# DLRM forward pass: embedding lookup, pairwise dot products, top MLP

A Trainium2 kernel in raw Bass, and a series of changes to it. Each change is traced through the code, then its result is given.

The kernel works through 2048 samples in four chunks of 512, each cut into four tiles. Twenty cold tables are fetched by indirect gathers on GpSimd into two slots of `rows` and transposed by PE. Six hot tables are split into a high and a low part and looked up by one-hot matmuls. Both kinds meet in `X` with the dense vector; PE forms the dot products of all vector pairs, ScalarE and VectorE move them through `G` and `Zt`, and the MLP of the previous chunk is interleaved with the current chunk's work. Every engine has its own stream, and counted semaphores alone order the streams against each other, with the first and last chunk traced separately around a loop.

## The inputs

The reference program's inputs, by name, type and shape:

~~~text
r_dense_proj: float32 [2048, 128]
ids: int32 [2048, 26]
tbl_0: float32 [125000, 128]
tbl_1: float32 [1250, 128]
tbl_2: float32 [12500, 128]
tbl_3: float32 [1000, 128]
tbl_4: float32 [1250, 128]
tbl_5: float32 [12500, 128]
tbl_6: float32 [12500, 128]
tbl_7: float32 [12500, 128]
tbl_8: float32 [1000, 128]
tbl_9: float32 [1250, 128]
tbl_10: float32 [1000, 128]
tbl_11: float32 [12500, 128]
tbl_12: float32 [1000, 128]
tbl_13: float32 [1250, 128]
tbl_14: float32 [1000, 128]
tbl_15: float32 [1000, 128]
tbl_16: float32 [1250, 128]
tbl_17: float32 [12500, 128]
tbl_18: float32 [1250, 128]
tbl_19: float32 [12500, 128]
tbl_20: float32 [1250, 128]
tbl_21: float32 [1000, 128]
tbl_22: float32 [12500, 128]
tbl_23: float32 [1250, 128]
tbl_24: float32 [1250, 128]
tbl_25: float32 [1250, 128]
W_top1: float32 [607, 512]
b_top1: float32 [512]
W_top2: float32 [512, 256]
b_top2: float32 [256]
W_top3: float32 [256, 1]
~~~

## The kernel

This version passes the check below.

~~~python
from contextlib import ExitStack
import concourse.bass as bass
from concourse import mybir
F32 = mybir.dt.float32
F32R = mybir.dt.float32r
I32 = mybir.dt.int32
ACT = mybir.ActivationFunctionType
ALU = mybir.AluOpType
P = 128
BATCH, D = 2048, 128
NT = 26
NV = NT + 1
HOT = (3, 8, 10, 12, 14, 15)
COLD = tuple(t for t in range(NT) if t not in HOT)
ROWS_HOT = 1000
KT = 8
KP = ROWS_HOT // KT
NH, NC = len(HOT), len(COLD)
CHUNK, TILES, PAIR = 512, 4, 256
CHUNKS = BATCH // CHUNK
GB = 4
TB = NC // GB
J = 4
GROUPS = CHUNK // J
GT = GROUPS // TILES
GG = 4
STEPS = GT // GG
NPAIR = NV * (NV - 1) // 2
ZK = 3
ZP = NPAIR // ZK
H1, H2 = 512, 256
M1, M2 = H1 // P, H2 // P
TRI = [range(m, min(m + 4, NV)) for m in range(1, NV, 4)]
NTRI = len(TRI)
NS = 32
HALF = KT // 2
HALVES = 2 * NH
SLOTS = (0,) + tuple(1 + t for t in HOT) + tuple(1 + t for t in COLD)
def pair_rows():
    rows = []
    for m in range(1, NV):
        for n in range(m):
            a, b = sorted((SLOTS[n], SLOTS[m]))
            rows.append(D + a * NV - a * (a + 1) // 2 + b - a - 1)
    return rows
def hot_half(s):
    return 3 * (s // 4) + s % 4 if s % 4 < 3 else None
MLP_AT = {1: ("z", 0), 2: ("z", 1), 3: ("z", 2), 5: ("h1", 0), 7: ("h1", 1), 9: ("h1", 2),
          11: ("h1", 3), 13: ("h2", 0), 14: ("h2", 1), 15: ("y", 0)}
MLP_ITEMS = list(MLP_AT.values())
def dlrm_kernel(nc, idx, ids_rows, dense_t, hot_tables, cold_tables, w1_pairs, w1_dense, b1, w2, b2, w3, out):
    ctx = ExitStack()
    with ctx:
        def sb(name, shape, dt=F32):
            return ctx.enter_context(nc.sbuf_tensor(name, shape, dt))
        def sem(name):
            return ctx.enter_context(nc.semaphore(name))
        ident = sb("ident", [P, P])
        row_no_i = sb("row_no_i", [P, KT], I32)
        row_no = sb("row_no", [P, KT])
        idx_sb = sb("idx_sb", [P, TILES, NC], I32)
        ids_b = sb("ids_b", [P, NH, PAIR], I32)
        tab_hi = sb("tab_hi", [P, NH, KT, D], F32R)
        tab_lo = sb("tab_lo", [P, NH, KT, D], F32R)
        onehot = sb("onehot", [P, 2, HALF, PAIR], F32R)
        rows = sb("rows", [P, 2, NC, D])
        X = sb("X", [P, TILES, P * NS])
        G = sb("G", [P, NV, GROUPS])
        Zt = sb("Zt", [P, J, NPAIR])
        dense_x = sb("dense_x", [P, CHUNK])
        dense_m = sb("dense_m", [P, CHUNK])
        z_hi = sb("z_hi", [P, ZK + 1, PAIR], F32R)
        z_lo = sb("z_lo", [P, ZK + 1, PAIR], F32R)
        w1_hi = sb("w1_hi", [P, ZK + 1, H1], F32R)
        w1_lo = sb("w1_lo", [P, ZK + 1, H1], F32R)
        w2_sb = sb("w2_sb", [P, M1, H2])
        w3_sb = sb("w3_sb", [P, M2])
        b1_sb = sb("b1_sb", [P, M1])
        b2_sb = sb("b2_sb", [P, M2])
        h1 = sb("h1", [P, M1, PAIR])
        h2 = sb("h2", [P, M2, PAIR])
        y_sb = sb("y_sb", [1, CHUNK])
        def hot_raw(q):
            return X[:, 2 + q // 3, (q % 3) * KT * D:(q % 3 + 1) * KT * D]
        g_flat = G[:, :, :].rearrange("p m g -> p (m g)")
        w1_raw = g_flat[:, 0:(ZK + 2) * H1].rearrange("p (k n) -> p k n", k=ZK + 2)
        ps_ids = ctx.enter_context(nc.psum_tensor("ps_ids", [P, 2, PAIR], F32))
        ps_hot = ctx.enter_context(nc.psum_tensor("ps_hot", [P, 512], F32))
        ps_xt = ctx.enter_context(nc.psum_tensor("ps_xt", [P, 2, GB * P], F32))
        ps_g = ctx.enter_context(nc.psum_tensor("ps_g", [P, 2, 512], F32))
        ps_m = ctx.enter_context(nc.psum_tensor("ps_m", [P, 2, 512], F32))
        idx_loaded = [sem(f"idx_loaded_{t}") for t in range(TILES)]
        gathered = [[sem(f"gathered_{r}_{b}") for b in range(TB)] for r in range(2)]
        ids_loaded = [sem(f"ids_loaded_{h}") for h in range(2)]
        ids_used = sem("ids_used")
        hot_loaded = [sem(f"hot_loaded_{q}") for q in range(NH)]
        slots_free = sem("slots_free")
        w1_loaded = sem("w1_loaded")
        small_loaded = sem("small_loaded")
        dense_x_loaded = sem("dense_x_loaded")
        dense_m_loaded = sem("dense_m_loaded")
        ident_zero = sem("ident_zero")
        ident_ready = sem("ident_ready")
        pad_ready = sem("pad_ready")
        iota_ready = sem("iota_ready")
        row_no_ready = sem("row_no_ready")
        hot_hi_ready = sem("hot_hi_ready")
        hot_ready = sem("hot_ready")
        wd_ready = sem("wd_ready")
        w_hi_ready = sem("w_hi_ready")
        w_ready = sem("w_ready")
        onehot_ready = sem("onehot_ready")
        onehot_used = sem("onehot_used")
        hot_in_x = sem("hot_in_x")
        dense_in_x = sem("dense_in_x")
        xt_done = sem("xt_done")
        xt_in_x = sem("xt_in_x")
        gram_done = sem("gram_done")
        gram_in_g = sem("gram_in_g")
        tri_done = sem("tri_done")
        zt_ready = sem("zt_ready")
        z_done = sem("z_done")
        z_hi_ready = sem("z_hi_ready")
        z_ready = sem("z_ready")
        zd_ready = sem("zd_ready")
        h1_done = sem("h1_done")
        h1_ready = sem("h1_ready")
        h2_done = sem("h2_done")
        h2_ready = sem("h2_ready")
        y_done = sem("y_done")
        y_ready = sem("y_ready")
        y_free = [sem(f"y_free_{u}") for u in range(2)]
        stored = [sem(f"stored_{u}") for u in range(2)]
        block = ctx.enter_context(nc.Block())
        @block.sync
        def _(sp):
            def load_ids(pair, h):
                sp.dma_start(ids_b[0:KP, 3 * h:3 * h + 3, :],
                             ids_rows[bass.ds(pair, 1), 3 * h:3 * h + 3, :].broadcast_to([KP, 3, PAIR])
                             ).then_inc(ids_loaded[h], 16)
            def store(chunk, u):
                sp.dma_start(out[bass.ds(chunk * CHUNK + u * PAIR, PAIR), :].rearrange("s o -> o s"),
                             y_sb[0:1, u * PAIR:(u + 1) * PAIR]).then_inc(stored[u], 16)
            def load_idx(k, t):
                sp.dma_start(idx_sb[:, t, :], idx[:, bass.ds(k, 1), :].rearrange("p o q -> p (o q)")
                             ).then_inc(idx_loaded[t], 16)
            for t in range(TILES):
                load_idx(t, t)
            for q in range(NH):
                sp.dma_start(hot_raw(q)[0:KP, :], hot_tables[q].rearrange("(p k) d -> p (k d)", k=KT)
                             ).then_inc(hot_loaded[q], 16)
                if q < 2:
                    load_ids(0, q)
            sp.dma_start(dense_x[:, :], dense_t[:, 0:CHUNK]).then_inc(dense_x_loaded, 16)
            sp.dma_start(w1_raw[0:ZP, 0:ZK, :], w1_pairs.rearrange("(k p) n -> p k n", p=ZP)).then_inc(w1_loaded, 16)
            sp.dma_start(w1_raw[:, ZK:ZK + 2, :], w1_dense.rearrange("(k p) n -> p k n", p=P)).then_inc(w1_loaded, 16)
            sp.dma_start(w2_sb[:, :, :], w2.rearrange("(k p) n -> p k n", p=P)).then_inc(small_loaded, 16)
            sp.dma_start(w3_sb[:, :], w3.rearrange("(k p) o -> p (k o)", p=P), allow_slow_non_contiguous=True).then_inc(small_loaded, 16)
            sp.dma_start(b1_sb[:, :], b1.rearrange("(k p) -> p k", p=P), allow_slow_non_contiguous=True).then_inc(small_loaded, 16)
            sp.dma_start(b2_sb[:, :], b2.rearrange("(k p) -> p k", p=P), allow_slow_non_contiguous=True).then_inc(small_loaded, 16)
            for u in range(2):
                sp.sem_inc(y_free[u], 1)
            for h in range(2):
                sp.wait_ge(ids_used, 3 * h + 3)
                load_ids(1, h)
            def next_idx(c, t):
                sp.wait_ge(xt_done, TB * (TILES * c + t + 1))
                load_idx(TILES * (c + 1) + t, t)
            def chunk(c, first, last):
                if not last:
                    next_idx(c, 0)
                    sp.wait_ge(dense_in_x, 4 * c + 4)
                    sp.dma_start(dense_x[:, :], dense_t[:, bass.ds((c + 1) * CHUNK, CHUNK)]).then_inc(dense_x_loaded, 16)
                    for h in range(2):
                        sp.wait_ge(ids_used, NH * (2 * c + 1) + 3 * h + 3)
                        load_ids(2 * c + 2, h)
                    next_idx(c, 1)
                if not first:
                    sp.wait_ge(y_ready, 2 * c - 1)
                    store(c - 1, 0)
                    sp.wait_ge(stored[0], 16 * c)
                    sp.sem_inc(y_free[0], 1)
                if not last:
                    next_idx(c, 2)
                    for h in range(2):
                        sp.wait_ge(ids_used, NH * (2 * c + 2) + 3 * h + 3)
                        load_ids(2 * c + 3, h)
                    next_idx(c, 3)
                if not first:
                    sp.wait_ge(zd_ready, 2 * c)
                sp.dma_start(dense_m[:, :], dense_t[:, bass.ds(c * CHUNK, CHUNK)]).then_inc(dense_m_loaded, 16)
                if not first:
                    sp.wait_ge(y_ready, 2 * c)
                    store(c - 1, 1)
                    sp.wait_ge(stored[1], 16 * c)
                    sp.sem_inc(y_free[1], 1)
            chunk(0, True, False)
            with sp.Fori(1, CHUNKS - 1) as c:
                chunk(c, False, False)
            chunk(CHUNKS - 1, False, True)
            for u in range(2):
                sp.wait_ge(y_ready, 2 * CHUNKS - 1 + u)
                store(CHUNKS - 1, u)
            for u in range(2):
                sp.wait_ge(stored[u], 16 * CHUNKS)
        @block.gpsimd
        def _(pool):
            pool.iota(row_no_i[:, :], pattern=[[1, KT]], base=0, channel_multiplier=KT).then_inc(iota_ready, 1)
            def gather_tile(c, t, first):
                k = TILES * c + t
                r = t % 2
                for q in range(NC):
                    if q % GB == 0 and not (first and t < 2):
                        pool.wait_ge(xt_done, TB * (k - 2) + q // GB + 1)
                    if q == 0:
                        pool.wait_ge(idx_loaded[t], 16 * (c + 1))
                    if q % GB == 0 and not first:
                        pool.sem_inc(slots_free, 1)
                    pool.indirect_dma_start(rows[:, r, q, :], None, cold_tables[q],
                                            bass.IndirectOffsetOnAxis(ap=idx_sb[:, t, q:q + 1], axis=0)
                                            ).then_inc(gathered[r][q // GB], 16)
            def chunk(c, first, last):
                for t in range(TILES):
                    if first and t == 0:
                        gather_tile(c, t, first)
                        pool.memset(ident[:, :], 0.0).then_inc(ident_zero, 1)
                        pool.wait_ge(ident_zero, 1)
                        pool.affine_select(out=ident[:, :], in_=ident[:, :], compare_op=ALU.not_equal, fill=1.0,
                                           base=0, pattern=[[-1, P]], channel_multiplier=1).then_inc(ident_ready, 1)
                    else:
                        gather_tile(c, t, first)
            chunk(0, True, False)
            with pool.Fori(1, CHUNKS - 1) as c:
                chunk(c, False, False)
            chunk(CHUNKS - 1, False, True)
        @block.tensor
        def _(pe):
            def hot_step(pair, half):
                q, part = half // 2, half % 2
                n = NH * pair + q
                pe.wait_ge(onehot_ready, HALVES * pair + half + 1)
                if part == 0:
                    pe.wait_ge(hot_in_x, n)
                for k in range(HALF):
                    for w in (tab_hi, tab_lo):
                        last = nc.tensor.matmul(ps_hot[:, 0:PAIR], w[0:KP, q, part * HALF + k, :],
                                                onehot[0:KP, part, k, :],
                                                start=(part == 0 and k == 0 and w is tab_hi),
                                                stop=(part == 1 and k == HALF - 1 and w is tab_lo))
                last.then_inc(onehot_used, 1)
            def turn_step(c, t, b, first_use):
                bank = (TB * t + b) % 2
                done = TB * (TILES * c + t) + b
                pe.wait_ge(gathered[t % 2][b], 16 * GB * (2 * c + t // 2 + 1))
                if not first_use:
                    pe.wait_ge(xt_in_x, done - 1)
                for i in range(GB):
                    last = nc.tensor.transpose(ps_xt[:, bank, i * P:(i + 1) * P], rows[:, t % 2, GB * b + i, :],
                                               ident[:, :])
                last.then_inc(xt_done, 1)
            def gram_step(c, t, b, first_use):
                k = TILES * c + t
                bank = b % 2
                if b == 0:
                    pe.wait_ge(hot_in_x, NH * (2 * c + t // 2 + 1))
                    pe.wait_ge(dense_in_x, 2 * (2 * c + t // 2 + 1))
                    pe.wait_ge(xt_in_x, TB * (k + 1))
                if not first_use:
                    pe.wait_ge(gram_in_g, STEPS * k + b - 1)
                for i in range(GG):
                    at = (GG * b + i) * J * NS
                    four = X[:, t, at:at + J * NS]
                    last = nc.tensor.matmul(ps_g[:, bank, i * J * NV:(i + 1) * J * NV], four,
                                            four.rearrange("p (j n) -> p j n", n=NS)[:, :, 0:NV], start=True, stop=True)
                last.then_inc(gram_done, 1)
            def triangle(c, first):
                pe.wait_ge(gram_in_g, STEPS * TILES * (c + 1))
                for i, ms in enumerate(TRI):
                    if i >= 2:
                        pe.wait_ge(zt_ready, NTRI * c + i - 1)
                    elif not first:
                        if i == 0:
                            pe.wait_ge(h2_ready, M2 * 2 * c)
                        else:
                            pe.wait_ge(y_ready, 2 * c)
                    for o, m in enumerate(ms):
                        last = nc.tensor.transpose(ps_m[:, i % 2, o * P:(o + 1) * P], G[:, m, :], ident[:, :])
                    last.then_inc(tri_done, 1)
            def three_passes(acc, w_hi, w_lo, x_hi, x_lo, rows_k, start, stop):
                nc.tensor.matmul(acc, w_hi(rows_k), x_hi(rows_k), start=start, stop=False)
                nc.tensor.matmul(acc, w_hi(rows_k), x_lo(rows_k), start=False, stop=False)
                return nc.tensor.matmul(acc, w_lo(rows_k), x_hi(rows_k), start=False, stop=stop)
            def mlp_item(c, u, what, i):
                U = 2 * (c - 1) + u
                n = MLP_ITEMS.index((what, i))
                bank = n % 2
                if what == "z":
                    pe.wait_ge(zt_ready, NTRI * c)
                    if i == 0 and u == 1:
                        pe.wait_ge(h2_ready, M2 * U)
                    elif i == 1 and u == 1:
                        pe.wait_ge(y_ready, U)
                    elif i == 2:
                        pe.wait_ge(z_ready, ZK * U + 1)
                    for jj in range(2):
                        last = nc.tensor.transpose(ps_m[0:ZP, bank, jj * P:(jj + 1) * P],
                                                   Zt[:, 2 * u + jj, i * ZP:(i + 1) * ZP], ident[:, :])
                    last.then_inc(z_done, 1)
                elif what == "h1":
                    pe.wait_ge(z_ready, ZK * U + ZK)
                    pe.wait_ge(zd_ready, U + 1)
                    if i >= 2:
                        pe.wait_ge(h1_ready, M1 * U + i - 1)
                    cols = slice(i * P, (i + 1) * P)
                    for k in (ZK, 0, 1, 2):
                        kp = P if k == ZK else ZP
                        last = three_passes(ps_m[:, bank, 0:PAIR],
                                            lambda r: w1_hi[0:r, k, cols], lambda r: w1_lo[0:r, k, cols],
                                            lambda r: z_hi[0:r, k, :], lambda r: z_lo[0:r, k, :],
                                            kp, k == ZK, k == ZK - 1)
                    last.then_inc(h1_done, 1)
                elif what == "h2":
                    pe.wait_ge(h1_ready, M1 * U + M1)
                    cols = slice(i * P, (i + 1) * P)
                    for k in range(M1):
                        last = nc.tensor.matmul(ps_m[:, bank, 0:PAIR], w2_sb[:, k, cols], h1[:, k, :],
                                                start=(k == 0), stop=(k == M1 - 1))
                    last.then_inc(h2_done, 1)
                else:
                    pe.wait_ge(h2_ready, M2 * U + M2)
                    for k in range(M2):
                        last = nc.tensor.matmul(ps_m[0:1, bank, 0:PAIR], w3_sb[:, k:k + 1], h2[:, k, :],
                                                start=(k == 0), stop=(k == M2 - 1))
                    last.then_inc(y_done, 1)
            def chunk(c, first, last):
                for t in range(TILES):
                    for b in range(STEPS):
                        s = STEPS * (t % 2) + b
                        gram_step(c, t, b, first and t == 0 and b < 2)
                        turn = b - (STEPS - TB)
                        if turn >= 0 and not (last and t == TILES - 1):
                            if t == TILES - 1:
                                turn_step(c + 1, 0, turn, False)
                            else:
                                turn_step(c, t + 1, turn, False)
                        if hot_half(s) is not None and not (last and t >= 2):
                            hot_step(2 * c + 1 + t // 2, hot_half(s))
                        if not first and s in MLP_AT:
                            mlp_item(c, t // 2, *MLP_AT[s])
                triangle(c, first)
            for half in range(HALVES):
                if half % 2 == 0:
                    pe.wait_ge(hot_ready, half // 2 + 1)
                hot_step(0, half)
            pe.wait_ge(ident_ready, 1)
            for b in range(TB):
                turn_step(0, 0, b, b < 2)
            pe.wait_ge(pad_ready, 1)
            chunk(0, True, False)
            pe.wait_ge(w_ready, 1)
            pe.wait_ge(small_loaded, 64)
            with pe.Fori(1, CHUNKS - 1) as c:
                chunk(c, False, False)
            chunk(CHUNKS - 1, False, True)
            for u in range(2):
                for what, i in MLP_ITEMS:
                    mlp_item(CHUNKS, u, what, i)
        @block.scalar
        def _(act):
            def pair_in_x(c, h):
                return X[:, 2 * h:2 * h + 2, :].rearrange("p t (s n) -> p t s n", n=NS)
            def hot_evac(c, h, pair, q):
                act.wait_ge(onehot_used, HALVES * pair + 2 * q + 2)
                if q == 0:
                    act.wait_ge(dense_x_loaded, 16 * (c + 1))
                    for t in range(2):
                        nc.scalar.copy(
                            pair_in_x(c, h)[:, t, :, 0].rearrange("p (g j) -> p g j", j=J),
                            dense_x[:, :].rearrange("p (j g) -> p g j", j=J)[:, GT * (2 * h + t):GT * (2 * h + t + 1), :])\
                          .then_inc(dense_in_x, 1)
                nc.scalar.copy(pair_in_x(c, h)[:, :, :, 1 + q],
                               ps_hot[:, 0:PAIR].rearrange("p (t s) -> p t s", t=2)).then_inc(hot_in_x, 1)
            def turn_evac(c, t, b):
                act.wait_ge(xt_done, TB * (TILES * c + t) + b + 1)
                n0 = 1 + NH + GB * b
                nc.scalar.copy(X[:, t, :].rearrange("p (s n) -> p s n", n=NS)[:, :, n0:n0 + GB],
                               ps_xt[:, (TB * t + b) % 2, :].rearrange("p (n s) -> p s n", n=GB)).then_inc(xt_in_x, 1)
            def gram_evac(c, t, b):
                k = TILES * c + t
                act.wait_ge(gram_done, STEPS * k + b + 1)
                g0 = GT * t + GG * b
                for j in range(J):
                    q = slice(32 * j, 32 * j + 32)
                    last = nc.scalar.copy(
                        G[q, :, g0:g0 + GG],
                        ps_g[q, b % 2, 0:GG * J * NV].rearrange("p (i m) -> p m i", i=GG)[:, NV * j:NV * (j + 1), :])
                last.then_inc(gram_in_g, 1)
            def mlp_item(c, u, what, i):
                U = 2 * (c - 1) + u
                bank = MLP_ITEMS.index((what, i)) % 2
                if what == "z":
                    act.wait_ge(z_done, ZK * U + i + 1)
                    if i == 0:
                        act.wait_ge(dense_m_loaded, 16 * c)
                        nc.scalar.copy(z_hi[:, ZK, :], dense_m[:, u * PAIR:(u + 1) * PAIR]).then_inc(z_hi_ready, 1)
                    nc.scalar.copy(z_hi[0:ZP, i, :], ps_m[0:ZP, bank, 0:PAIR]).then_inc(z_hi_ready, 1)
                elif what == "h1":
                    act.wait_ge(h1_done, M1 * U + i + 1)
                    nc.scalar.activation(h1[:, i, :], ps_m[:, bank, 0:PAIR], ACT.Relu, bias=b1_sb[:, i:i + 1]
                                         ).then_inc(h1_ready, 1)
                elif what == "h2":
                    act.wait_ge(h2_done, M2 * U + i + 1)
                    nc.scalar.activation(h2[:, i, :], ps_m[:, bank, 0:PAIR], ACT.Relu, bias=b2_sb[:, i:i + 1]
                                         ).then_inc(h2_ready, 1)
            def chunk(c, first, last):
                if not first:
                    act.wait_ge(tri_done, NTRI * c)
                for t in range(TILES):
                    for b in range(STEPS):
                        s = STEPS * (t % 2) + b
                        gram_evac(c, t, b)
                        turn = b - (STEPS - TB)
                        if turn >= 0 and not (last and t == TILES - 1):
                            if t == TILES - 1:
                                turn_evac(c + 1, 0, turn)
                            else:
                                turn_evac(c, t + 1, turn)
                        half = hot_half(s)
                        if half is not None and half % 2 == 1 and not (last and t >= 2):
                            if t >= 2:
                                hot_evac(c + 1, 0, 2 * c + 2, half // 2)
                            else:
                                hot_evac(c, 1, 2 * c + 1, half // 2)
                        if not first and s in MLP_AT:
                            mlp_item(c, t // 2, *MLP_AT[s])
            for q in range(NH):
                act.wait_ge(hot_loaded[q], 16)
                nc.scalar.copy(tab_hi[0:KP, q, :, :].rearrange("p k d -> p (k d)"), hot_raw(q)[0:KP, :]
                               ).then_inc(hot_hi_ready, 1)
            for q in range(NH):
                hot_evac(0, 0, 0, q)
            act.wait_ge(w1_loaded, 32)
            nc.scalar.copy(w1_hi[0:ZP, 0:ZK, :], w1_raw[0:ZP, 0:ZK, :]).then_inc(w_hi_ready, 1)
            act.wait_ge(wd_ready, 1)
            nc.scalar.copy(w1_hi[:, ZK, :], w1_raw[:, ZK, :]).then_inc(w_hi_ready, 1)
            act.wait_ge(small_loaded, 64)
            for b in range(TB):
                turn_evac(0, 0, b)
            act.wait_ge(w_ready, 1)
            chunk(0, True, False)
            with act.Fori(1, CHUNKS - 1) as c:
                chunk(c, False, False)
            chunk(CHUNKS - 1, False, True)
            for u in range(2):
                for what, i in MLP_ITEMS:
                    mlp_item(CHUNKS, u, what, i)
        @block.vector
        def _(dve):
            def make_onehot(pair, half):
                q, part = half // 2, half % 2
                done = HALVES * pair + half
                if part == 0:
                    h = q // 3
                    dve.wait_ge(ids_loaded[h], 16 * (pair + 1))
                    nc.vector.tensor_copy(ps_ids[0:KP, q % 2, :], ids_b[0:KP, q, :]).then_inc(ids_used, 1)
                    dve.wait_ge(ids_used, NH * pair + q + 1)
                if not (isinstance(pair, int) and done < 2):
                    dve.wait_ge(onehot_used, done - 1)
                for k in range(HALF):
                    kk = part * HALF + k
                    last = nc.vector.tensor_scalar(onehot[0:KP, part, k, :], ps_ids[0:KP, q % 2, :],
                                                   row_no[0:KP, kk:kk + 1], None, ALU.is_equal)
                last.then_inc(onehot_ready, 1)
            def triangle(c):
                for i, ms in enumerate(TRI):
                    dve.wait_ge(tri_done, NTRI * c + i + 1)
                    for o, m in enumerate(ms):
                        off = m * (m - 1) // 2
                        last = nc.vector.tensor_copy(
                            Zt[:, :, off:off + m],
                            ps_m[:, i % 2, o * P:(o + 1) * P].rearrange("p (j n) -> p j n", j=J)[:, :, 0:m])
                    last.then_inc(zt_ready, 1)
            def mlp_item(c, u, what, i):
                U = 2 * (c - 1) + u
                bank = MLP_ITEMS.index((what, i)) % 2
                if what == "z":
                    if i == 0:
                        dve.wait_ge(z_hi_ready, (ZK + 1) * U + 1)
                        nc.vector.tensor_tensor(z_lo[:, ZK, :], dense_m[:, u * PAIR:(u + 1) * PAIR], z_hi[:, ZK, :],
                                                ALU.subtract).then_inc(zd_ready, 1)
                    dve.wait_ge(z_hi_ready, (ZK + 1) * U + 2 + i)
                    nc.vector.tensor_tensor(z_lo[0:ZP, i, :], ps_m[0:ZP, bank, 0:PAIR], z_hi[0:ZP, i, :],
                                            ALU.subtract).then_inc(z_ready, 1)
                elif what == "y":
                    dve.wait_ge(y_done, U + 1)
                    dve.wait_ge(y_free[u], c)
                    nc.vector.tensor_copy(y_sb[0:1, u * PAIR:(u + 1) * PAIR], ps_m[0:1, bank, 0:PAIR]
                                          ).then_inc(y_ready, 1)
            def chunk(c, first, last):
                for t in range(TILES):
                    for b in range(STEPS):
                        s = STEPS * (t % 2) + b
                        half = hot_half(s)
                        if half is not None and not (last and t >= 2):
                            pair = 2 * c + 1 + t // 2
                            if half + 1 < HALVES:
                                make_onehot(pair, half + 1)
                            elif not (last and t >= 1):
                                make_onehot(pair + 1, 0)
                        if not first and s in MLP_AT:
                            mlp_item(c, t // 2, *MLP_AT[s])
                triangle(c)
            dve.wait_ge(iota_ready, 1)
            nc.vector.tensor_copy(row_no[:, :], row_no_i[:, :]).then_inc(row_no_ready, 1)
            dve.wait_ge(row_no_ready, 1)
            for q in range(NH):
                if q < 2:
                    make_onehot(0, q)
                dve.wait_ge(hot_hi_ready, q + 1)
                nc.vector.tensor_tensor(tab_lo[0:KP, q, :, :].rearrange("p k d -> p (k d)"), hot_raw(q)[0:KP, :],
                                        tab_hi[0:KP, q, :, :].rearrange("p k d -> p (k d)"),
                                        ALU.subtract).then_inc(hot_ready, 1)
            for half in range(2, HALVES):
                make_onehot(0, half)
            dve.wait_ge(hot_ready, NH)
            nc.vector.memset(X[:, :, :].rearrange("p t (s n) -> p t s n", n=NS)[:, :, :, NV:NS], 0.0).then_inc(pad_ready, 1)
            dve.wait_ge(w1_loaded, 32)
            nc.vector.tensor_tensor(w1_raw[:, ZK, :], w1_raw[:, ZK, :], w1_raw[:, ZK + 1, :], ALU.add).then_inc(wd_ready, 1)
            dve.wait_ge(w_hi_ready, 1)
            nc.vector.tensor_tensor(w1_lo[0:ZP, 0:ZK, :], w1_raw[0:ZP, 0:ZK, :], w1_hi[0:ZP, 0:ZK, :], ALU.subtract)
            dve.wait_ge(w_hi_ready, 2)
            dve.wait_ge(wd_ready, 1)
            nc.vector.tensor_tensor(w1_lo[:, ZK, :], w1_raw[:, ZK, :], w1_hi[:, ZK, :], ALU.subtract).then_inc(w_ready, 1)
            make_onehot(1, 0)
            chunk(0, True, False)
            with dve.Fori(1, CHUNKS - 1) as c:
                chunk(c, False, False)
            chunk(CHUNKS - 1, False, True)
            for u in range(2):
                for what, i in MLP_ITEMS:
                    mlp_item(CHUNKS, u, what, i)
def kernel(**inputs):
    import numpy as np
    import concourse.bacc as bacc
    from concourse.bass_utils import run_bass_kernel_spmd
    a = {n: np.asarray(v) for n, v in inputs.items()}
    ids = a["ids"].reshape(CHUNKS, J, TILES, GT, NT)
    idx = np.ascontiguousarray(ids[..., list(COLD)].transpose(3, 1, 0, 2, 4)).reshape(P, CHUNKS * TILES, NC)
    ids_rows = np.ascontiguousarray(ids[..., list(HOT)].transpose(0, 4, 2, 3, 1)).reshape(CHUNKS, NH, 2, PAIR)
    ids_rows = np.ascontiguousarray(ids_rows.transpose(0, 2, 1, 3)).reshape(2 * CHUNKS, NH, PAIR)
    w1 = a["W_top1"]
    arrays = {
        "idx": idx,
        "ids_rows": ids_rows,
        "dense_t": np.ascontiguousarray(a["r_dense_proj"].T),
        "w1_pairs": np.ascontiguousarray(w1[np.array(pair_rows())]),
        "w1_dense": np.ascontiguousarray(np.concatenate([w1[0:D], w1[D + NPAIR:]])),
        "b1": a["b_top1"], "w2": a["W_top2"], "b2": a["b_top2"], "w3": a["W_top3"],
    }
    for t in HOT + COLD:
        arrays[f"tbl_{t}"] = a[f"tbl_{t}"]
    nc = bacc.Bacc("TRN2", target_bir_lowering=False, num_devices=1)
    ap = {n: nc.dram_tensor(n, v.shape, mybir.dt.from_np(v.dtype), kind="ExternalInput").ap()
          for n, v in arrays.items()}
    out = nc.dram_tensor("out", (BATCH, 1), F32, kind="ExternalOutput").ap()
    dlrm_kernel(nc, ap["idx"], ap["ids_rows"], ap["dense_t"], [ap[f"tbl_{t}"] for t in HOT],
                [ap[f"tbl_{t}"] for t in COLD], ap["w1_pairs"], ap["w1_dense"], ap["b1"], ap["w2"], ap["b2"],
                ap["w3"], out)
    r = run_bass_kernel_spmd(nc, [arrays], core_ids=[0])
    return r.results[0]["out"]
~~~

## The check

Each version is built for the chip and then run in the instruction-level simulator with its race detector on. The run must end, and the outputs must be finite and agree with the reference within bounds. A version can fail by a data race (a PSUM bank conflict among them), a semaphore race, a deadlock, NaN or inf, wrong values, a read of memory that it has not written, or a refusal by the build. The simulator fills memory that was never written with NaN and refuses most reads of bytes that still belong to an earlier tile.

## Change 1, to the kernel above

~~~diff
--- before.py
+++ after.py
@@ -192,8 +192,6 @@
                 if not first:
                     sp.wait_ge(y_ready, 2 * c)
                     store(c - 1, 1)
-                    sp.wait_ge(stored[1], 16 * c)
-                    sp.sem_inc(y_free[1], 1)
             chunk(0, True, False)
             with sp.Fori(1, CHUNKS - 1) as c:
                 chunk(c, False, False)
@@ -493,7 +491,7 @@
                                             ALU.subtract).then_inc(z_ready, 1)
                 elif what == "y":
                     dve.wait_ge(y_done, U + 1)
-                    dve.wait_ge(y_free[u], c)
+                    dve.wait_ge(stored[u], 16 * (c - 1))
                     nc.vector.tensor_copy(y_sb[0:1, u * PAIR:(u + 1) * PAIR], ps_m[0:1, bank, 0:PAIR]
                                           ).then_inc(y_ready, 1)
             def chunk(c, first, last):
~~~

The change makes VectorE wait on `stored[u]` instead of `y_free[u]` before writing `y_sb`, and drops the sync queue's in-loop wait on `stored[1]` and its increment of `y_free[1]`. Two things are to be checked: whether `16 * (c - 1)` is the count at which the earlier store has read its half of `y_sb`, and whether at most one store per `stored[u]` is in flight.

The `y` item of trip `c`, for `c` from 1 to 4, writes half `u` of `y_sb`. The previous content of that half leaves by `store(c - 2, u)`, store number `c - 1` on `stored[u]`. At 16 per store the waits are 0, 16, 32 and 48, the counts after zero to three completed stores. The sync queue issues those three in its chunks 1 to 3, each after a `y_ready` count from an earlier trip's copy, so no wait depends on itself.

The Trainium skill's page "DMA: Bandwidth & Descriptors" warns that two transfers in flight on one semaphore can fill each other's counts, and that only the full 16 means landed. Here `store(c - 1, u)` waits for `y_ready` at `2 * c - 1` or `2 * c`, raised by the copy that had already waited for `stored[u]` at `16 * (c - 1)`. The earlier store is finished before the next is issued, for `u = 1` too, where the sync queue's own wait is gone.

`y_free[0]` and, once at the start, `y_free[1]` are still incremented with no waiter. The closing waits for `16 * CHUNKS` cover all four stores of each half.

Verdict: it passes the check.

Result: the version passed the check.

## Change 2, on top of change 1

~~~diff
--- before.py
+++ after.py
@@ -158,8 +158,6 @@
             sp.dma_start(w3_sb[:, :], w3.rearrange("(k p) o -> p (k o)", p=P), allow_slow_non_contiguous=True).then_inc(small_loaded, 16)
             sp.dma_start(b1_sb[:, :], b1.rearrange("(k p) -> p k", p=P), allow_slow_non_contiguous=True).then_inc(small_loaded, 16)
             sp.dma_start(b2_sb[:, :], b2.rearrange("(k p) -> p k", p=P), allow_slow_non_contiguous=True).then_inc(small_loaded, 16)
-            for u in range(2):
-                sp.sem_inc(y_free[u], 1)
             for h in range(2):
                 sp.wait_ge(ids_used, 3 * h + 3)
                 load_ids(1, h)
@@ -178,8 +176,6 @@
                 if not first:
                     sp.wait_ge(y_ready, 2 * c - 1)
                     store(c - 1, 0)
-                    sp.wait_ge(stored[0], 16 * c)
-                    sp.sem_inc(y_free[0], 1)
                 if not last:
                     next_idx(c, 2)
                     for h in range(2):
~~~

The change removes the remaining increments of `y_free` and the sync queue's in-loop wait on `stored[0]` after the first store of each chunk. Two things are to be checked: whether no engine still needs a count from `y_free`, and whether VectorE's wait on `stored[0]` alone keeps the first half of `y_sb` intact until its store has finished.

In the version it starts from, `y_free` appears in its declaration, in the two opening increments and in the increment of `y_free[0]` after each first store. VectorE's `y` item waits for `stored[u]` there, and no `wait_ge` takes `y_free`. Removing the increments leaves no wait short of a count.

The first half of `y_sb` is columns 0 to 255. In trip `c` VectorE waits for `stored[0]` at `16 * (c - 1)`, copies, and raises `y_ready` to `2 * c - 1`. The sync queue waits for that value and issues `store(c - 1, 0)`, which brings `stored[0]` to `16 * c`. The next copy into this half belongs to trip `c + 1` and waits for exactly `16 * c`. Each write follows the read before it, and one store of this half at a time is in flight.

Without its own wait the sync queue merely reaches `next_idx(c, 2)`, `load_ids` and the `dense_m` load sooner. Those carry waits on `xt_done`, `ids_used` and `zd_ready`, and none touches `y_sb`. The final wait for 64 still covers the last store.

Verdict: it passes the check.

Result: the version passed the check.

## Change 3, on top of change 2

~~~diff
--- before.py
+++ after.py
@@ -85,7 +85,7 @@
         g_flat = G[:, :, :].rearrange("p m g -> p (m g)")
         w1_raw = g_flat[:, 0:(ZK + 2) * H1].rearrange("p (k n) -> p k n", k=ZK + 2)
         ps_ids = ctx.enter_context(nc.psum_tensor("ps_ids", [P, 2, PAIR], F32))
-        ps_hot = ctx.enter_context(nc.psum_tensor("ps_hot", [P, 512], F32))
+        ps_hot = ctx.enter_context(nc.psum_tensor("ps_hot", [P, 2, PAIR], F32))
         ps_xt = ctx.enter_context(nc.psum_tensor("ps_xt", [P, 2, GB * P], F32))
         ps_g = ctx.enter_context(nc.psum_tensor("ps_g", [P, 2, 512], F32))
         ps_m = ctx.enter_context(nc.psum_tensor("ps_m", [P, 2, 512], F32))
@@ -218,6 +218,7 @@
                     if first and t == 0:
                         gather_tile(c, t, first)
                         pool.memset(ident[:, :], 0.0).then_inc(ident_zero, 1)
+                        pool.memset(X[:, :, :].rearrange("p t (s n) -> p t s n", n=NS)[:, :, :, NV:NS], 0.0).then_inc(pad_ready, 1)
                         pool.wait_ge(ident_zero, 1)
                         pool.affine_select(out=ident[:, :], in_=ident[:, :], compare_op=ALU.not_equal, fill=1.0,
                                            base=0, pattern=[[-1, P]], channel_multiplier=1).then_inc(ident_ready, 1)
@@ -233,11 +234,11 @@
                 q, part = half // 2, half % 2
                 n = NH * pair + q
                 pe.wait_ge(onehot_ready, HALVES * pair + half + 1)
-                if part == 0:
-                    pe.wait_ge(hot_in_x, n)
+                if part == 0 and not (isinstance(pair, int) and n < 2):
+                    pe.wait_ge(hot_in_x, n - 1)
                 for k in range(HALF):
                     for w in (tab_hi, tab_lo):
-                        last = nc.tensor.matmul(ps_hot[:, 0:PAIR], w[0:KP, q, part * HALF + k, :],
+                        last = nc.tensor.matmul(ps_hot[:, q % 2, :], w[0:KP, q, part * HALF + k, :],
                                                 onehot[0:KP, part, k, :],
                                                 start=(part == 0 and k == 0 and w is tab_hi),
                                                 stop=(part == 1 and k == HALF - 1 and w is tab_lo))
@@ -342,6 +343,8 @@
                         if not first and s in MLP_AT:
                             mlp_item(c, t // 2, *MLP_AT[s])
                 triangle(c, first)
+            pe.wait_ge(ident_ready, 1)
+            pe.wait_ge(pad_ready, 1)
             for half in range(HALVES):
                 if half % 2 == 0:
                     pe.wait_ge(hot_ready, half // 2 + 1)
@@ -373,7 +376,7 @@
                             dense_x[:, :].rearrange("p (j g) -> p g j", j=J)[:, GT * (2 * h + t):GT * (2 * h + t + 1), :])\
                           .then_inc(dense_in_x, 1)
                 nc.scalar.copy(pair_in_x(c, h)[:, :, :, 1 + q],
-                               ps_hot[:, 0:PAIR].rearrange("p (t s) -> p t s", t=2)).then_inc(hot_in_x, 1)
+                               ps_hot[:, q % 2, :].rearrange("p (t s) -> p t s", t=2)).then_inc(hot_in_x, 1)
             def turn_evac(c, t, b):
                 act.wait_ge(xt_done, TB * (TILES * c + t) + b + 1)
                 n0 = 1 + NH + GB * b
@@ -516,8 +519,6 @@
                                         ALU.subtract).then_inc(hot_ready, 1)
             for half in range(2, HALVES):
                 make_onehot(0, half)
-            dve.wait_ge(hot_ready, NH)
-            nc.vector.memset(X[:, :, :].rearrange("p t (s n) -> p t s n", n=NS)[:, :, :, NV:NS], 0.0).then_inc(pad_ready, 1)
             dve.wait_ge(w1_loaded, 32)
             nc.vector.tensor_tensor(w1_raw[:, ZK, :], w1_raw[:, ZK, :], w1_raw[:, ZK + 1, :], ALU.add).then_inc(wd_ready, 1)
             dve.wait_ge(w_hi_ready, 1)
~~~

The change splits `ps_hot` into alternating halves with a looser `hot_in_x` wait, moves the padding memset of `X` from VectorE to GpSimd, and adds early PE waits on `ident_ready` and `pad_ready`. Two things are to be checked: whether PE and ScalarE can use the two halves of `ps_hot` at once, and whether the memset is ordered against the `hot_raw` staging in `X`.

`ps_hot` is 2 x 256 x 4 = 2048 bytes per partition, so its halves fill one PSUM bank on all 128 partitions. `hot_step` now waits for `hot_in_x` at `n - 1`, and not at all for `n < 2`, so evacuation `n - 1` may still be reading the other half while PE writes. A PE write and a ScalarE read of one bank and quadrant collide even on disjoint columns: one fault. PE reaches it only after the added `pe.wait_ge(pad_ready, 1)`, which stands ahead of the first `hot_step`.

`pad_ready` is now raised by GpSimd's memset alone, so that memset comes earlier. It writes columns 27 to 31 of every 32 in all of `X`, and `hot_raw(0)` is `X[:, 2, 0:1024]`. GpSimd's only wait before it is `idx_loaded[0]` at 16, which says nothing of `hot_loaded`, `hot_hi_ready` or `hot_ready`.

VectorE's subtract for `q = 0` reads `hot_raw(0)` with nothing between it and the memset. The write to `X` races with that read, and zeros can replace table entries before they are split.

Verdict: it fails with a data race.

Result: the version failed with a data race.

~~~text
RaceCondition: Single-core race (core 0)
WRITE(X) without proper synchronization with prior op READ(X) which is DVE instruction #7, but this WRITE is only synchronized with DVE instructions through #0.
Prior Instruction I-4658 : DVE TensorTensor wait:S[hot_hi_ready]>=1 out=[dt.float32r@tab_lo_set:[[6144, 125], [1, 1024]]] in=[dt.float32@X_set+8192:[[16384, 125], [1, 1024]], dt.float32r@tab_hi_set:[[6144, 125], [1, 1024]]] op=AluOpType.subtract  update:S[hot_ready]++1
Current Instruction I-302 :  PL Memset out=[dt.float32@X_set+27:[[16384, 128], [32, 512], [1, 5]]] mode=Const constant=0  update:S[pad_ready]++1
~~~

## Change 4, on top of change 2

~~~diff
--- before.py
+++ after.py
@@ -129,7 +129,6 @@
         h2_ready = sem("h2_ready")
         y_done = sem("y_done")
         y_ready = sem("y_ready")
-        y_free = [sem(f"y_free_{u}") for u in range(2)]
         stored = [sem(f"stored_{u}") for u in range(2)]
         block = ctx.enter_context(nc.Block())
         @block.sync
@@ -346,10 +345,8 @@
                 if half % 2 == 0:
                     pe.wait_ge(hot_ready, half // 2 + 1)
                 hot_step(0, half)
-            pe.wait_ge(ident_ready, 1)
             for b in range(TB):
                 turn_step(0, 0, b, b < 2)
-            pe.wait_ge(pad_ready, 1)
             chunk(0, True, False)
             pe.wait_ge(w_ready, 1)
             pe.wait_ge(small_loaded, 64)
~~~

The change deletes the declaration of `y_free` and removes PE's waits on `ident_ready` and `pad_ready` ahead of the first chunk. Two things are to be checked: whether another chain of waits puts the zeroing of the padding columns of `X` before the first `gram_step`, and whether one puts the `affine_select` that completes `ident` before the first transpose in `turn_step`.

VectorE zeroes the padding columns and later issues the add that raises `wd_ready`. The Trainium skill's page "PSUM — Partial Sum Buffer" describes VectorE's queue as strict FIFO, so the memset stands ahead. ScalarE passes `act.wait_ge(wd_ready, 1)` before its five `turn_evac(0, 0, b)` calls, which bring `xt_in_x` to 5, and `gram_step(0, 0, 0)` waits for `TB * (k + 1)` = 5. The padding stays ordered without `pad_ready`. The deleted `y_free` declaration had no other mention left.

GpSimd's stream runs the iota, the 20 gathers of tile 0, the memset of `ident`, a wait for `ident_zero`, and then the `affine_select` that raises `ident_ready`. PE's first `turn_step` waits for `gathered[0][0]` at 64; all five `gathered[0]` groups come from gathers issued before the memset. PE's earlier waits, `hot_ready`, `onehot_ready` and `hot_in_x`, lead back to GpSimd only through `iota_ready`, its first instruction.

No remaining wait names `ident_ready`. The first transpose can read `ident` while the `affine_select` is still to write it: a data race on `ident`.

Verdict: it fails with a data race.

Result: the version failed with a data race.

~~~text
RaceCondition: Single-core race (core 0)
READ(ident) without proper synchronization with prior op WRITE(ident) which is Pool instruction #28, but this READ is only synchronized with Pool instructions through #6.
Prior Instruction I-303 :  PL TensorScalarAffineSelect out=[dt.float32@ident_set:[[128, 128], [1, 128]]] in=[R[Pool_val_1065353216_304], dt.float32@ident_set:[[128, 128], [1, 128]]] base=0 pattern=[[-1, 128]] channel_multiplier=1 compare_op=AluOpType.not_equal fill_value=nan  update:S[ident_ready]++1
Current Instruction I-1257 :  PE Matmult wait:S[gathered_0_0]>=64 out=[dt.float32@ps_xt_set:[[1024, 128], [1, 128]]] in=[dt.float32@ident_set:[[128, 128], [1, 128]], dt.float32@rows_set:[[5120, 128], [1, 128]]] start_tensor_calc=True stop_tensor_calc=True is_transpose=True tile_size=(128, 128) tile_position=(0, 0) 
~~~
